# A change to a kernel

A Trainium2 kernel in raw Bass. Each change is traced through the code before it is run; then its result is given, and at the end why.

## The inputs

The reference program's inputs, by name, type and shape:

~~~text
x: float32 [2, 2048, 512]
ctx_1024: float32 [2, 128, 512]
mask_1xSxS2_ff0: float32 [1, 2048, 128]
L0_xattn_kernel_q: float32 [1, 1, 512, 512]
L0_xattn_kernel_k: float32 [1, 1, 512, 512]
L0_xattn_kernel_v: float32 [1, 1, 512, 512]
L0_xattn_bias_q: float32 [512]
L0_xattn_bias_k: float32 [512]
L0_xattn_bias_v: float32 [512]
L0_ffn_weight: float32 [512, 512]
L0_ffn_bias: float32 [512]
L1_xattn_W: float32 [512, 1024]
L1_xattn_b: float32 [512]
L1_ffn_Wg: float32 [512, 16]
L1_ffn_bg: float32 [16]
L1_ffn_w1: float32 [16, 512, 512]
L1_ffn_b1: float32 [16, 1]
L1_ffn_w2: float32 [16, 512, 512]
L1_ffn_b2: float32 [16, 1]
L1_ffn_w3: float32 [16, 512, 512]
L1_ffn_b3: float32 [16, 1]
~~~

## The kernel

This version passes the check below. Parts that the changes do not touch are left out, as marked.

~~~python
from collections import namedtuple
from contextlib import ExitStack
import numpy as np
import concourse.bass as bass
from concourse import mybir
F32 = mybir.dt.float32
F32R = mybir.dt.float32r
FP8 = mybir.dt.float8e4
U32 = mybir.dt.uint32
ALU = mybir.AluOpType
ACT = mybir.ActivationFunctionType
AX_X = mybir.AxisListType.X
P = 128
# ... lines 14 to 19 left out
def build(nc, io):
    B, S, D = io.x.shape
    KEYS = io.mask_t.shape[0]
    E = io.wg.shape[1]
    TOP = P
    C = D // P
    GRP = 4
    GT = GRP * P
    N = B * S // P
    G = N // GRP
    GB = G // B
    NB = D // QBLK
    SEG = G * E
    ROWS = B * E
    CB = B * KEYS
# ... lines 35 to 46 stand in the diff
    sm = namedtuple("Semaphores", sem_names)(*[ctx.enter_context(nc.semaphore(n)) for n in sem_names])
    XR = 10
    RAW = 3
    WR = 5
    sem_x = [ctx.enter_context(nc.semaphore(f"x_in{i}")) for i in range(XR)]
    sem_mask = [ctx.enter_context(nc.semaphore(f"mask_in{i}")) for i in range(2)]
    sem_seg = [ctx.enter_context(nc.semaphore(f"logits_out{i}")) for i in range(2)]
    sem_bn = [ctx.enter_context(nc.semaphore(f"sums{i}")) for i in range(4)]
    sem_x3 = [ctx.enter_context(nc.semaphore(f"x3_out{i}")) for i in range(2)]
    sem_xn4 = [ctx.enter_context(nc.semaphore(f"xn4_out{i}")) for i in range(2)]
    sem_raw = [ctx.enter_context(nc.semaphore(f"raw_in{i}")) for i in range(RAW)]
    sem_tok = [[ctx.enter_context(nc.semaphore(f"tok_in{i}{b}")) for b in range(B)] for i in range(2)]
    sem_add = [ctx.enter_context(nc.semaphore(f"added{b}")) for b in range(B)]
    top = [-(-nc.sbuf_base // 64) * 64]
    def place(name, shape, dt=F32, at=None):
        size = int(np.prod(shape[1:])) * mybir.dt.size(dt)
        off = top[0] if at is None else at
        if at is None:
            top[0] = off + -(-size // 32) * 32
        return nc.alloc_sbuf_tensor_at(name, shape, dt, offset=off)
    ident = place("ident", [P, P])
    segbase = place("segbase", [P, 1])
    bq = place("bq", [P, C])
# ... lines 70 to 75 stand in the diff
    seg = place("seg_logits", [P, GT])
    b1 = place("b1", [P, E])
# ... lines 78 to 88 left out
    wg_raw = place("wg_raw", [P, C, E])
# ... lines 90 to 93 left out
    wq_h, wq_l = place("wq_h", [P, C, D], F32R), place("wq_l", [P, C, D], F32R)
    at_wf = top[0]
    wf_h, wf_l = place("wf_h", [P, C, D], F32R), place("wf_l", [P, C, D], F32R)
    at_wc = top[0]
    wc_h, wc_l = place("wc_h", [P, C, D], F32R), place("wc_l", [P, C, D], F32R)
    k_h, k_l = place("kT_h", [P, C, CB], F32R), place("kT_l", [P, C, CB], F32R)
    v_h, v_l = place("v_h", [P, B, D], F32R), place("v_l", [P, B, D], F32R)
    mask = [place(f"mask{i}", [P, GT]) for i in range(2)]
    x_in = [place(f"x{i}", [P, D]) for i in range(XR)]
    xn1 = place("xn1", [P, D])
    q32 = [place(f"q32_{i}", [P, GT]) for i in range(2)]
    s32 = place("s32", [P, GT])
    s_h, s_l = place("s_h", [P, GT], F32R), place("s_l", [P, GT], F32R)
# ... lines 107 to 110 left out
    xT1 = [[place(f"xT1_{i}{n}", [P, C, GT], F32R) for n in "hl"] for i in range(2)]
    at_qt = top[0]
    q_h, q_l = place("qT_h", [P, C, GT], F32R), place("qT_l", [P, C, GT], F32R)
    at_x4 = top[0]
    x4_h, x4_l = place("x4T_h", [P, C, GT], F32R), place("x4T_l", [P, C, GT], F32R)
    at_ab = top[0]
# ... lines 117 to 120 left out
    at_cd = top[0]
    x2 = [place(f"x2_{i}", [P, D]) for i in range(2)]
    xn3 = place("xn3", [P, D])
    x3_h, x3_l = place("x3T_h", [P, C, P], F32R), place("x3T_l", [P, C, P], F32R)
    x3 = [place(f"x3_{i}", [P, D]) for i in range(2)]
    xn4 = [place(f"xn4_{i}", [P, D]) for i in range(2)]
# ... lines 127 to 146 stand in the diff
    pos = place("pos", [P, TOP], U32)
    pack = place("pack", [P, 2 * TOP + 1])
# ... lines 149 to 166 left out
    y = [[place(f"y{i}{b}", [P, D]) for b in range(B)] for i in range(2)]
    assert top[0] <= nc.sbuf_usable_end, (top[0], nc.sbuf_usable_end)
    def banks(*names):
# ... lines 170 to 176 stand in the diff
    def rows_on_all(v, n):
        return v.rearrange("(a n) -> a n", a=1).to_broadcast([P, n])
    def link(eng, ins, sem, chain):
        chain[0] += 1
        ins.then_inc(sem, 1)
        eng.wait_ge(sem, chain[0])
    def three_passes(pe, out, pairs):
        last = None
        n = 0
        for a_h, a_l, b_h, b_l in pairs:
            for a, b in ((a_h, b_h), (a_h, b_l), (a_l, b_h)):
                last = pe.matmul(out, a, b, start=(n == 0), stop=(n == 3 * len(pairs) - 1))
                n += 1
        return last
    def four_transposes(pe, bank, src):
        for c in range(C):
            last = pe.transpose(bank[:, c * P:(c + 1) * P], src[:, c * P:(c + 1) * P], ident[:, :])
        return last
# ... lines 195 to 198 left out
    def in4(bank):
        return bank[:, :].rearrange("p (c t) -> p c t", c=C)
    def batch(k):
        return k // (N // B)
    def cols(j):
        return slice((j % GRP) * P, (j % GRP + 1) * P)
# ... lines 205 to 207 left out
    def q_of(n):
        return n // GRP, n % GRP, n
# ... lines 210 to 215 left out
    def logits_of(k):
        g = (k - 6) // GRP
        return g if (k - 6) % GRP == 0 and 0 <= g < G else None
    def counts(order):
# ... lines 220 to 229 stand in the diff
    order += [(E - 1, 2)]
    when = {w: i for i, w in enumerate(order)}
    AHEAD = 3
    def lo_done(eng, i):
        if i < AHEAD:
            eng.wait_ge(sm.g_w, i + 1)
        else:
            eng.wait_ge(sm.d_w, i - AHEAD + 1)
    def phase1_over(eng):
        eng.wait_ge(sm.p_c, N)
        eng.wait_ge(sm.p_l, G)
        eng.wait_ge(sm.d_x3, N)
        eng.wait_ge(sm.a_l, G)
        for s in range(2):
# ... lines 244 to 255 stand in the diff
            eng.wait_ge(sm.p_y, B * (e + 1))
        else:
            eng.wait_ge(sm.p_h, 4 * e + 2 * layer + 2)
    block = ctx.enter_context(nc.Block())
    @block.sync
    def _(sp):
        def load_x(j):
            if j >= XR:
                sp.wait_ge(sm.d_x1, j - XR + 1)
            sp.dma_start(x_in[j % XR][:, :], x_tiles[j]).then_inc(sem_x[j % XR], 16)
        def load_mask(g):
            if g >= 2:
                sp.wait_ge(sm.d_s, g - 1)
            s = (g % GB) * GT
            sp.dma_start(mask[g % 2][:, :], io.mask_t[:, s:s + GT]).then_inc(sem_mask[g % 2], 16)
        x_tiles = io.x.rearrange("b (n p) d -> (b n) p d", p=P)
        out_tiles = io.out.rearrange("b (n p) d -> (b n) p d", p=P)
        xn4_tiles = io.xn4.rearrange("(n p) d -> n p d", p=P)
# ... lines 274 to 309 stand in the diff
            if k + XR < N:
                load_x(k + XR)
            g = k // GRP
            if k % GRP == 0 and 1 < g + 1 < G:
                load_mask(g + 1)
            j = k - 3
            if valid(j):
                sp.wait_ge(sm.d_x3, j + 1)
                sp.dma_start(out_tiles[j], x3[j % 2][:, :]).then_inc(sem_x3[j % 2], 16)
                sp.wait_ge(sm.a_xn4, j + 1)
                sp.dma_start(xn4_tiles[j], xn4[j % 2][:, :]).then_inc(sem_xn4[j % 2], 16)
            g = logits_of(k - 1)
            if g is not None:
                sp.wait_ge(sm.a_l, g + 1)
                first = g // GB * E * GB + g % GB
                sp.dma_start(seg[first:first + (E - 1) * GB + 1:GB, :], lt[:, :]).then_inc(sem_seg[g % 2], 16)
        def load_raw(i):
            e, layer = order[i]
            if i >= RAW:
                sp.wait_ge(sm.a_w, i - RAW + 1)
                lo_done(sp, i - RAW)
            sp.dma_start(w_raw[i % RAW][:, :, :], chunked(io.w[layer][e])).then_inc(sem_raw[i % RAW], 16)
# ... lines 332 to 334 left out
        sp.wait_ge(sm.k_top, 1)
        sp.wait_ge(sm.a_soft, 1)
        sp.dma_start(cand[:, :, :], pack[:, :]).then_inc(sm.k_cand, 16)
# ... lines 338 to 340 left out
    def _(pe):
# ... lines 342 to 344 left out
        def t1(j):
            pe.wait_ge(sm.a_xn1, j + 1)
            if j == 0:
# ... lines 348 to 356 stand in the diff
            if j >= 1:
                pe.wait_ge(sm.d_lo4, j)
            four_transposes(pe, ps_ta, xn4[j % 2]).then_inc(sm.p_t4, 1)
        def t2(j):
            pe.wait_ge(sm.g_xd, j + 1)
            pe.wait_ge(sm.d_lo1, min(j + 10, N))
            if j >= 1:
                pe.wait_ge(sm.d_lo2, j)
            four_transposes(pe, ps_tb, xd).then_inc(sm.p_t2, 1)
        def t3(j):
            pe.wait_ge(sm.a_xn3, j + 1)
            if j >= 2:
# ... lines 369 to 379 stand in the diff
            xh, xl = xT1[g % 2]
            e = slice(c * P, (c + 1) * P)
            three_passes(pe, ps_q[n % 2][:, :], [(wq_h[:, d, e], wq_l[:, d, e], xh[:, d, :], xl[:, d, :])
                                                 for d in range(C)]).then_inc(sm.p_q, 1)
        def scores(g):
# ... lines 385 to 391 stand in the diff
            three_passes(pe, ps_s[:, :], [(k_h[:, c, keys], k_l[:, c, keys], q_h[:, c, :], q_l[:, c, :])
# ... lines 393 to 475 stand in the diff
                ffn(k - 1)
            if valid(k + 9):
                t1(k + 9)
            if scores_of(k) is not None:
# ... lines 480 to 485 stand in the diff
                    keep_warm(4 if valid(k) else 9, wq_h, ps_q[0])
                t4(k - 3)
# ... lines 488 to 499 left out
        pe.transpose(ps[1][:, 0:ROWS], top_i[:, :], ident[0:ROWS, 0:ROWS]).then_inc(sm.k_tr, 1)
        pe.wait_ge(sm.k_out, 1)
        pe.transpose(ps[0][:, 0:ROWS], top_v[:, :], ident[0:ROWS, 0:ROWS]).then_inc(sm.k_tr, 1)
        def tokens(e):
            for b in range(B):
# ... lines 505 to 509 left out
                four_transposes(pe, ps_tok[b], tok[e % 2][:, b, :]).then_inc(sm.p_tok, 1)
# ... lines 511 to 514 left out
        def hidden(e, layer):
# ... lines 516 to 523 left out
            for pair in range(2):
# ... lines 525 to 527 left out
                for o in range(2):
                    c = 2 * pair + o
                    f = slice(c * P, (c + 1) * P)
                    last = three_passes(pe, ps_hid[n % 4][:, o * B * P:(o + 1) * B * P],
                                        [(wh[:, d, f], wl[:, d, f], xh[:, d, :], xl[:, d, :]) for d in range(C)])
                last.then_inc(sm.p_h, 1)
# ... lines 534 to 562 left out
    def _(act):
        def norm(which, j, src, dst, sem, g_sem):
# ... lines 565 to 567 left out
            act.activation(dst[:, :], src[:, :], ACT.Identity, bias=r[:, n, 2:3], scale=r[:, n, 1:2])\
                .then_inc(sem, 1)
# ... lines 570 to 621 stand in the diff
            act.wait_ge(sm.p_q, n + 1)
            if n >= 2:
                act.wait_ge(sm.g_qlo, n - 1)
            act.activation(q32[n % 2][:, :], ps_q[n % 2][:, :], ACT.Relu, bias=bq[:, c:c + 1])
            act.wait_ge(sm.p_s, g)
# ... lines 627 to 680 stand in the diff
                act.wait_ge(sm.p_c, j)
                hi(sm.a_hi3, x3_h[:, :, :], in4(ps_ta))
            g = logits_of(k - 1)
            if g is not None:
                act.wait_ge(sm.p_l, g + 1)
                if g == 0:
                    act.wait_ge(sm.c_late, LATE)
                if g >= 1:
                    act.wait_ge(sem_seg[(g - 1) % 2], 16 * ((g - 1) // 2 + 1))
                act.activation(lt[:, :], ps_s[0:E, :], ACT.Identity, bias=bg[:, 0:1]).then_inc(sm.a_l, 1)
# ... lines 691 to 705 left out
            if valid(j):
                act.wait_ge(sm.p_t4, j + 1)
                act.wait_ge(sm.p_l, j // GRP)
# ... lines 709 to 733 left out
        act.activation(eg[:, :], cand[:, :, 0], ACT.Exp, bias=gmax[:, 1:2]).then_inc(sm.a_soft, 1)
        act.wait_ge(sm.k_exp, 3)
        act.activation(ge[1][:, 0:TOP], top_v[:, :], ACT.Exp, bias=gmax[:, 1:2]).then_inc(sm.a_soft, 1)
# ... lines 737 to 741 left out
        def relu(e, layer, pair):
# ... lines 743 to 746 left out
            bias = (b1, b2)[layer][:, e:e + 1]
# ... lines 748 to 752 left out
            src = ps_hid[n % 4][:, :].rearrange("p (a t) -> p a t", a=2)
            act.activation(h_h[layer][:, 2 * pair:2 * pair + 2, :], src, ACT.Relu, bias=bias).then_inc(sm.a_h, 1)
# ... lines 755 to 772 left out
    def _(dve):
        chain = [0]
        def then(ins):
            link(dve, ins, sm.d_chain, chain)
        bn_count = [0] * 4
        def sums(which, j, src):
            dve.bn_stats(bn6[which][:, j % 2, :], src[:, :]).then_inc(sem_bn[which], 1)
# ... lines 780 to 783 left out
        def stats(which, j, src, sem):
            sums(which, j, src)
            mean_var(which, j, sem)
        def lo(sem, dst, src, hi_part):
            dve.tensor_tensor(dst, src, hi_part, ALU.subtract).then_inc(sem, 1)
        def quantise_scales(am, r75, sc, rec):
            then(dve.tensor_scalar(sc, am, r75, SCALE_FLOOR, ALU.mult, ALU.max))
# ... lines 791 to 823 stand in the diff
                am, sc, rec = (t[:, :] for t in wstat)
                then(dve.tensor_reduce(am, w, AX_X, ALU.max, apply_absolute_value=True))
                quantise_scales(am, 1.0 / FP6_MAX, sc, rec)
                then(dve.tensor_scalar(rec, rec, 1.0 / FP6_TO_FP8, None, ALU.mult))
                then(dve.tensor_scalar(sc, sc, FP6_TO_FP8, None, ALU.mult))
# ... lines 829 to 861 stand in the diff
            dve.tensor_tensor(s32[:, :], s32[:, :], mask[g % 2][:, :], ALU.add).then_inc(sm.d_s, 1)
# ... lines 863 to 904 stand in the diff
                dve.wait_ge(sem_x[j % XR], 16 * (j // XR + 1))
                dve.scalar_tensor_tensor(x1[j % 2][:, :], ps_av[:, :], 0.0, x_in[j % XR][:, :], ALU.max, ALU.add)\
# ... lines 907 to 911 left out
            if valid(j):
                dve.wait_ge(sm.p_c, j + 1)
                dve.wait_ge(sm.g_x2b, j + 1)
# ... lines 915 to 917 left out
                dve.tensor_tensor(x3[j % 2][:, :], ps_c[:, :], x2[j % 2][:, :], ALU.add).then_inc(sm.d_x3, 1)
# ... lines 919 to 928 left out
            if valid(k):
                dve.wait_ge(sm.d_amax, k + 1)
                r = rstd[1][:, k % 4, :]
                dve.wait_ge(sm.g_r2, k + 1)
                if k >= 1:
                    dve.wait_ge(sm.g_xd, k)
                dve.tensor_scalar(xs[:, :], amax[:, :], r[:, 2:3], SCALE_FLOOR, ALU.mult, ALU.max)\
                    .then_inc(sm.d_xs, 1)
                dve.wait_ge(sm.d_xs, k + 1)
                then(dve.reciprocal(xrec[:, :], xs[:, :]))
# ... lines 939 to 944 stand in the diff
                lo(sm.d_lo3, x3_l[:, :, :], in4(ps_ta), x3_h[:, :, :])
            j = k + 9
            if valid(j):
                lo1(j)
            j = k - 1
            if valid(j):
                dve.wait_ge(sm.p_f, j + 1)
                dve.wait_ge(sm.g_x1b, j + 1)
                dve.tensor_tensor(x2[j % 2][:, :], ps_f[:, :], x1[j % 2][:, :], ALU.add).then_inc(sm.d_x2, 1)
# ... lines 954 to 962 left out
            if valid(k - 3):
                j = k - 3
                dve.wait_ge(sm.a_hi4, j + 1)
                lo(sm.d_lo4, x4_l[:, :, cols(j)], in4(ps_ta), x4_h[:, :, cols(j)])
            j = k + 10
            if valid(j):
                mean_var(0, j, sm.d_st1)
# ... lines 970 to 975 stand in the diff
            now = seg if r == 0 else left[r % 3]
            eight = pack[:, 8 * r:8 * r + 8]
# ... lines 978 to 982 left out
            if r == 0:
                dve.tensor_scalar(negm[:, :], pack[:, 0:1], -1.0, None, ALU.mult).then_inc(sm.k_exp, 1)
# ... lines 985 to 988 left out
            last = now
        dve.tensor_scalar(pack[:, TOP:2 * TOP], pos[:, :], segbase[:, 0:1], None, ALU.add).then_inc(sm.k_top, 1)
        dve.wait_ge(sm.k_cand, 16)
        then(dve.tensor_reduce(gmax[:, 0:1], cand[:, :, 0], AX_X, ALU.max))
        dve.tensor_scalar(gmax[:, 1:2], gmax[:, 0:1], -1.0, None, ALU.mult).then_inc(sm.k_exp, 1)
        def put(ins):
            chain[0] += 1
            ins.then_inc(sm.d_chain, 1)
# ... lines 997 to 1007 left out
        while reach:
            def half(t, h, s=reach):
# ... lines 1010 to 1049 left out
        dve.tensor_tensor(es[:, :], eg[:, :], cand[:, :, 2 * TOP], ALU.mult).then_inc(sm.k_sum, 1)
# ... lines 1051 to 1056 left out
        dve.tensor_scalar(top_v[:, :], ge[1][:, 0:TOP], gmax[:, 3:4], None, ALU.mult).then_inc(sm.k_out, 1)
# ... lines 1058 to 1068 left out
        def hidden_lo(e, layer, pair):
            n = 4 * e + 2 * layer + pair
            dve.wait_ge(sm.a_h, n + 1)
            src = h32[n % 2][:, :].rearrange("p (a t) -> p a t", a=2)
            part = slice(2 * pair, 2 * pair + 2)
            lo(sm.d_hlo, h_l[layer][:, part, :], src, h_h[layer][:, part, :])
        def weighted(e, b):
# ... lines 1076 to 1078 left out
            dve.tensor_scalar(y[e % 2][b][:, :], ps_y[b][:, :], b3[:, e:e + 1], vals[:, b * E + e:b * E + e + 1],
                              ALU.add, ALU.mult).then_inc(sm.d_y, 1)
# ... lines 1081 to 1101 left out
    def _(pool):
        chain = [0]
        def then(ins):
            link(pool, ins, sm.g_chain, chain)
        def rstd_of(which, j, d_sem, sem):
# ... lines 1107 to 1110 left out
            if which == 1:
                pool.tensor_scalar(r[:, 2:3], r[:, 1:2], 1.0 / FP6_MAX, None, ALU.mult).then_inc(sem, 1)
            else:
                pool.tensor_scalar(r[:, 2:3], m[:, 0:1], r[:, 1:2], -1.0, ALU.mult, ALU.mult).then_inc(sem, 1)
        def lo(sem, dst, src, hi_part):
            pool.tensor_tensor(dst, src, hi_part, ALU.subtract).then_inc(sem, 1)
        pool.memset(eps_exp[:, :], -0.5).then_inc(sm.g_set, 1)
        pool.wait_ge(sm.g_set, GS["half"])
        def q_lo(g, c, n):
            pool.wait_ge(sm.a_q, n + 1)
# ... lines 1121 to 1127 stand in the diff
        rstd1(1)
        rstd1(2)
# ... lines 1130 to 1161 stand in the diff
                rstd_of(3, k - 3, sm.d_st4, sm.g_r4)
            if valid(k):
                pool.wait_ge(sm.d_xs, k + 1)
                then(pool.tensor_scalar(xs64[:, :], xs[:, :], FP6_TO_FP8, None, ALU.mult))
                pool.wait_ge(sm.d_q8, k + 1)
                pool.wait_ge(sm.p_t2, k)
                pool.tensor_tensor(blocks(xd[:, :]), blocks(q8[:, :]), spread(xs64[:, :], NB), ALU.mult)\
# ... lines 1169 to 1174 stand in the diff
            g = scores_of(k)
            if g is not None:
                s_lo(g)
# ... lines 1178 to 1191 left out
        def add(e):
# ... lines 1193 to 1217 left out
INPUTS = [
# ... lines 1219 to 1235 left out
    ("w2", "L1_ffn_w2", None),
    ("b2", "L1_ffn_b2", lambda a: a[:, 0]),
# ... lines 1238 to 1244 stand in the diff
    from concourse.bass_utils import run_bass_kernel_spmd
    nc = bacc.Bacc("TRN2", target_bir_lowering=False, num_devices=1)
    arrays, io = {}, {}
# ... lines 1248 to 1253 left out
    for name, a in arrays.items():
        io[name] = nc.dram_tensor(name, a.shape, mybir.dt.from_np(a.dtype), kind="ExternalInput").ap()
    shape = arrays["x"].shape
    io["w"] = [io["w1"], io["w2"], io["w3"]]
    io["out"] = nc.dram_tensor("out", shape, F32, kind="ExternalOutput").ap()
    io["xn4"] = nc.dram_tensor("xn4", (shape[0] * shape[1], shape[2]), F32, kind="Internal").ap()
# ... lines 1260 to 1262 left out
~~~

## The check

Each version is built for the chip and then run in the instruction-level simulator with its race detector on. The run must end, and the outputs must be finite and agree with the reference within bounds. A version can fail by a data race, a semaphore race, a deadlock, NaN or inf, wrong values, a read of memory that it has not written, or a refusal by the build. The simulator fills memory that was never written with NaN and refuses most reads of bytes that still belong to an earlier tile. The race detector takes semaphore waits and drains, with what follows from them, as order. Queue order serves between TensorE's matmuls and transposes, except in the row-tile case below; on another engine it does not order a compute instruction's write after an earlier compute instruction's read, whatever the distance. It also counts as data races, when nothing orders them, two engines on one PSUM bank and 32-partition quadrant, reads included; two matmuls from different row tiles of one tiling mode into one bank and quadrant; and two Pool instructions in which different Q7 cores both read or both write the same 16 partitions, the cores being counted from each operand's start partition. A wait on an engine's compute instruction covers its earlier compute instructions. Most reads of SBUF or PSUM bytes last written under another tensor's name are refused, padding included.

## Change 1, to the kernel above

~~~diff
--- before.py
+++ after.py
@@ -35,12 +35,12 @@
     assert D == 512 and KEYS == P and SEG == P and C == GRP and S % GT == 0
     ctx = ExitStack()
     sem_names = """
-        c_ident c_misc c_ctx c_vbias c_late c_wq c_wk c_wv c_wf c_wc1 c_wc2
+        c_ident c_misc c_wg c_ctx c_vbias c_late c_wq0 c_wq1 c_wk c_wv c_wf c_wc1 c_wc2
         a_set d_set g_set p_set d_chain g_chain
         p_av p_t1 p_t2 p_t3 p_t4 p_q p_f p_c p_s p_l
         d_x1 d_st1 d_st2 d_st3 d_st4 d_lo1 d_lo2 d_lo3 d_lo4 d_x2 d_x3 d_xs d_q8 d_amax d_s d_shi
         a_xn1 a_xc a_xn3 a_xn4 a_hi1 a_hi2 a_hi3 a_hi4 a_q a_s a_l
-        g_r1 g_r2 g_r3 g_r4 g_x1b g_xd g_qlo g_x2b g_slo
+        g_r1 g_r2 g_r3 g_r4 g_x1b g_xd g_qlo g_x2b s_lo
         k_top k_cand k_sum k_exp k_tr k_out k_pos a_soft
         a_w d_w g_w p_tok a_thi d_tlo a_h d_hlo p_h p_y d_y
     """.split()
@@ -70,6 +70,7 @@
     bk = place("bk", [P, C])
     bg = place("bg", [E, 1])
     eps_exp = place("minus_half", [P, 1])
+    warm = place("warm", [P, 1])
     fbias = place("ffn_bias", [P, D])
     cbias = place("mix_bias", [P, B, D])
     at_seg = top[0]
@@ -127,20 +128,15 @@
     assert top[0] <= nc.sbuf_usable_end, (top[0], nc.sbuf_usable_end)
     KB = 1024
     stage = [place(f"stage{i}", [P, C, D], at=at)
-             for i, at in enumerate((at_cd, at_cd + 8 * KB, at_wc, at_wc + 8 * KB))]
+             for i, at in enumerate((at_cd, at_cd + 8 * KB, at_x4 + 8 * KB, at_x4))]
     vbias = place("v_bias", [P, D], at=at_cd + 16 * KB)
-    ctx_raw = place("ctx_raw", [P, C, CB], at=at_ab)
-    ctx_h = place("ctx_h", [P, C, CB], F32R, at=at_ab + 4 * KB)
-    ctx_l = place("ctx_l", [P, C, CB], F32R, at=at_ab + 8 * KB)
-    cm_h = place("ctx_mean_h", [P, C * B, P], F32R, at=at_ab + 4 * KB)
-    cm_l = place("ctx_mean_l", [P, C * B, P], F32R, at=at_ab + 8 * KB)
-    tw_h = place("setup_w_h", [P, C, D], F32R, at=at_x4)
-    tw_l = place("setup_w_l", [P, C, D], F32R, at=at_x4 + 8 * KB)
-    wv_h = place("wv_h", [P, C, D], F32R, at=at_wf)
-    wv_l = place("wv_l", [P, C, D], F32R, at=at_wf + 8 * KB)
+    ctx_raw = place("ctx_raw", [P, C, CB], at=at_wc + 8 * KB)
+    v32 = place("v32", [P, B, D], at=at_wc + 12 * KB)
+    k32 = place("k32", [P, C, CB], at=at_ab + 4 * KB)
     wf8 = place("ffn_w_fp8", [P, C * D], FP8, at=at_lt)
     wstat = [place(f"ffn_w_stat{i}", [P, C * NB], at=at_seg + 256 * i) for i in range(3)]
-    cmean = place("ctx_mean", [P, C * B], at=at_seg + KB)
+    csum = place("ctx_sum", [P, C * B], at=at_seg + KB)
+    ccol = place("mix_mean", [P, C * B], at=at_seg + KB + 64)
     top[0] = phase_base
     left = [place(f"left{i}", [P, GT]) for i in range(3)]
     exps = place("exps", [P, GT])
@@ -170,7 +166,7 @@
         return [ctx.enter_context(nc.psum_tensor(n, [P, GT], F32)) for n in names]
     ps = banks(*[f"bank{i}" for i in range(8)])
     ps_ta, ps_tb, ps_q, ps_av, ps_f, ps_c, ps_s = ps[0], ps[1], ps[2:4], ps[4], ps[5], ps[6], ps[7]
-    ps_wf = (ps_ta, ps_av, ps_f, ps_c)
+    ps_wf = (ps_f, ps_av, ps_ta, ps_c)
     ps_tok, ps_hid, ps_y = ps[0:2], ps[2:6], ps[6:8]
     def chunked(w):
         return w.rearrange("(c p) n -> p c n", p=P)
@@ -220,10 +216,10 @@
         at = {what: n + 1 for n, what in enumerate(order.split())}
         at["all"] = len(order.split())
         return at
-    A = counts("wq ctx wk wv k k wc2 cm wf wf wf wf wc1")
-    V = counts("wq ctx wk wg mean k k wf8 v v wf wf wf wf cm wc2 bias bias")
-    T = counts("k k v v wf wf wf wf mix mix")
-    GS = counts("half wv wf wc1")
+    A = counts("wq0 k0 wq1 k1 k2 k3 v0 wf0 wf1 wf2 wf3 wc1 col v1")
+    V = counts("mean wq0 wq1 k01 k23 wf8 va0 v0 wf0 wf1 wf2 wf3 va1 v1 wc1 bias0 bias1 wg")
+    T = counts("k0 k1 k2 k3 v0 wf0 wf1 wf2 wf3 v1 col row0 row1")
+    GS = counts("half wf")
     order = [(0, 0), (0, 1)]
     for e in range(1, E):
         order += [(e, 0), (e - 1, 2), (e, 1)]
@@ -244,12 +240,8 @@
             eng.wait_ge(sem_x3[s], 16 * (N // 2))
             eng.wait_ge(sem_xn4[s], 16 * (N // 2))
             eng.wait_ge(sem_seg[s], 16 * (G // 2))
-    def setup_over(eng):
-        eng.wait_ge(sm.a_set, A["all"])
-        eng.wait_ge(sm.d_set, V["all"])
-        eng.wait_ge(sm.p_set, T["all"])
-    def w1_split(eng):
-        eng.wait_ge(sm.g_set, GS["all"])
+    def bank1(j):
+        return ps_ta if j in (1, 3) else ps_tb
     def used(eng, i):
         e, layer = order[i]
         if layer == 2:
@@ -274,36 +266,36 @@
         load_x(0)
         sp.dma_start(ident[:, :], io.ident).then_inc(sm.c_ident, 16)
         load_x(1)
-        sp.dma_start(stage[0][:, :, :], chunked(io.wq)).then_inc(sm.c_wq, 16)
+        load_x(2)
+        load_x(3)
         sp.dma_start(ctx_raw[:, :, :], chunked(io.ctx_t)).then_inc(sm.c_ctx, 16)
-        load_x(2)
         sp.dma_start(stage[1][:, :, :], chunked(io.wk)).then_inc(sm.c_wk, 16)
+        sp.dma_start(bk[:, :], io.bk).then_inc(sm.c_misc, 16)
         sp.dma_start(bq[:, :], io.bq).then_inc(sm.c_misc, 16)
-        sp.dma_start(bk[:, :], io.bk).then_inc(sm.c_misc, 16)
-        sp.dma_start(wg_raw[:, :, :], chunked(io.wg)).then_inc(sm.c_misc, 16)
-        load_x(3)
+        sp.dma_start(stage[0][:, 0:2, :], chunked(io.wq)[:, 0:2, :]).then_inc(sm.c_wq0, 16)
+        sp.dma_start(stage[0][:, 2:4, :], chunked(io.wq)[:, 2:4, :]).then_inc(sm.c_wq1, 16)
         load_x(4)
-        sp.dma_start(stage[2][:, :, :], chunked(io.wv)).then_inc(sm.c_wv, 16)
-        sp.dma_start(vbias[:, :], rows_on_all(io.bv, D)).then_inc(sm.c_vbias, 16)
         load_x(5)
         sp.dma_start(stage[3][:, :, :], chunked(io.wf)).then_inc(sm.c_wf, 16)
         load_x(6)
         load_x(7)
+        sp.dma_start(stage[2][:, :, :], chunked(io.wv)).then_inc(sm.c_wv, 16)
+        sp.dma_start(vbias[:, :], rows_on_all(io.bv, D)).then_inc(sm.c_vbias, 16)
         load_mask(0)
-        sp.wait_ge(sm.a_set, A["wq"])
-        sp.wait_ge(sm.d_set, V["wq"])
+        sp.wait_ge(sm.a_set, A["wq1"])
+        sp.wait_ge(sm.d_set, V["wq1"])
         sp.dma_start(stage[0][:, :, :], chunked(io.wc_t[0:D, :])).then_inc(sm.c_wc1, 16)
-        sp.wait_ge(sm.a_set, A["wk"])
-        sp.wait_ge(sm.d_set, V["wk"])
-        sp.dma_start(stage[1][:, :, :], chunked(io.wc_t[D:2 * D, :])).then_inc(sm.c_wc2, 16)
         load_x(8)
         load_x(9)
-        load_mask(1)
-        sp.dma_start(bg[:, :], io.bg).then_inc(sm.c_late, 16)
-        sp.dma_start(segbase[:, :], io.segbase).then_inc(sm.c_late, 16)
+        sp.wait_ge(sm.p_set, T["k3"])
+        sp.dma_start(stage[1][:, :, :], chunked(io.wc_t[D:2 * D, :])).then_inc(sm.c_wc2, 16)
         sp.dma_start(fbias[:, :], rows_on_all(io.bf, D)).then_inc(sm.c_late, 16)
         for b in range(B):
             sp.dma_start(cbias[:, b, :], rows_on_all(io.bc, D)).then_inc(sm.c_late, 16)
+        load_mask(1)
+        sp.dma_start(wg_raw[:, :, :], chunked(io.wg)).then_inc(sm.c_wg, 16)
+        sp.dma_start(bg[:, :], io.bg).then_inc(sm.c_late, 16)
+        sp.dma_start(segbase[:, :], io.segbase).then_inc(sm.c_late, 16)
         for dst, src in ((b1, io.b1), (b2, io.b2), (b3, io.b3)):
             sp.dma_start(dst[:, :], rows_on_all(src, E)).then_inc(sm.c_late, 16)
         for k in range(0, LAST + 1):
@@ -348,9 +340,11 @@
                 pe.wait_ge(sm.c_ident, 16)
             if j >= 10:
                 pe.wait_ge(sm.d_lo2, j - 9)
-            elif j >= 1:
+            elif j >= 5:
                 pe.wait_ge(sm.d_lo1, j)
-            four_transposes(pe, ps_tb, xn1).then_inc(sm.p_t1, 1)
+            elif j >= 2:
+                pe.wait_ge(sm.d_lo1, j - 1)
+            four_transposes(pe, bank1(j), xn1).then_inc(sm.p_t1, 1)
         def t4(j):
             pe.wait_ge(sm.a_xn4, j + 1)
             pe.wait_ge(sm.d_lo3, min(j + 2, N))
@@ -369,11 +363,13 @@
                 pe.wait_ge(sm.d_lo4, j - 1)
             elif j >= 1:
                 pe.wait_ge(sm.d_lo3, j)
+            else:
+                pe.wait_ge(sm.d_set, V["va1"])
             four_transposes(pe, ps_ta, xn3).then_inc(sm.p_t3, 1)
         def q_chunk(g, c, n):
             if n == 0:
-                pe.wait_ge(sm.a_set, A["wq"])
-                pe.wait_ge(sm.d_set, V["wq"])
+                pe.wait_ge(sm.a_set, A["wq1"])
+                pe.wait_ge(sm.d_set, V["wq1"])
             pe.wait_ge(sm.d_lo1, GRP * (g + 1))
             if n >= 2:
                 pe.wait_ge(sm.a_q, n - 1)
@@ -385,7 +381,9 @@
             b = g // GB
             pe.wait_ge(sm.g_qlo, GRP * (g + 1))
             if g == 0:
-                pe.wait_ge(sm.d_set, V["v"])
+                pe.wait_ge(sm.d_set, V["k23"])
+            if g == 1:
+                pe.wait_ge(sm.d_set, V["bias1"])
             pe.wait_ge(sm.a_s, g)
             pe.wait_ge(sm.a_l, max(0, g - 1))
             keys = slice(b * KEYS, (b + 1) * KEYS)
@@ -393,83 +391,103 @@
                                           for c in range(C)]).then_inc(sm.p_s, 1)
         def attend(j):
             g, b = j // GRP, batch(j)
-            pe.wait_ge(sm.g_slo, g + 1)
+            pe.wait_ge(sm.s_lo, g + 1)
             pe.wait_ge(sm.d_x1, j)
+            if j == 0:
+                pe.wait_ge(sm.d_set, V["wf1"])
+            if j == N // B:
+                pe.wait_ge(sm.d_set, V["v1"])
             three_passes(pe, ps_av[:, :], [(s_h[:, cols(j)], s_l[:, cols(j)], v_h[:, b, :], v_l[:, b, :])])\
                 .then_inc(sm.p_av, 1)
         def ffn(j):
             pe.wait_ge(sm.d_lo2, j + 1)
             pe.wait_ge(sm.d_x2, j)
+            if j == 0:
+                pe.wait_ge(sm.d_set, V["wf3"])
+                pe.wait_ge(sm.a_set, A["col"])
             three_passes(pe, ps_f[:, :], [(xd_h[:, d, :], xd_l[:, d, :], wf_h[:, d, :], wf_l[:, d, :])
                                           for d in range(C)]).then_inc(sm.p_f, 1)
         def mix(j):
             pe.wait_ge(sm.d_lo3, j + 1)
             pe.wait_ge(sm.d_x3, j)
+            if j == 0:
+                pe.wait_ge(sm.d_set, V["bias0"])
             three_passes(pe, ps_c[:, :], [(x3_h[:, d, :], x3_l[:, d, :], wc_h[:, d, :], wc_l[:, d, :])
                                           for d in range(C)]).then_inc(sm.p_c, 1)
         def logits(g):
             pe.wait_ge(sm.d_lo4, GRP * (g + 1))
+            if g == 0:
+                pe.wait_ge(sm.d_set, V["wg"])
             pe.wait_ge(sm.a_s, min(g + 2, G))
             pe.wait_ge(sm.a_l, g)
             three_passes(pe, ps_s[0:E, :], [(wg_h[:, d, :], wg_l[:, d, :], x4_h[:, d, :], x4_l[:, d, :])
                                             for d in range(C)]).then_inc(sm.p_l, 1)
         def keys():
-            pe.wait_ge(sm.a_set, A["wk"])
-            pe.wait_ge(sm.d_set, V["wk"])
+            pe.wait_ge(sm.c_ctx, 16)
+            pe.wait_ge(sm.c_wk, 16)
             for c in range(C):
                 e = slice(c * P, (c + 1) * P)
                 out = (ps_av, ps_f)[c // 2][:, (c % 2) * CB:(c % 2 + 1) * CB]
-                last = three_passes(pe, out, [(tw_h[:, d, e], tw_l[:, d, e], ctx_h[:, d, :], ctx_l[:, d, :])
-                                              for d in range(C)])
-                if c % 2:
-                    last.then_inc(sm.p_set, 1)
-        def values():
-            pe.wait_ge(sm.a_set, A["wv"])
-            pe.wait_ge(sm.g_set, GS["wv"])
-            for b in range(B):
-                keys = slice(b * KEYS, (b + 1) * KEYS)
-                three_passes(pe, (ps_c, ps_s)[b][:, :],
-                             [(ctx_h[:, d, keys], ctx_l[:, d, keys], wv_h[:, d, :], wv_l[:, d, :])
-                              for d in range(C)]).then_inc(sm.p_set, 1)
+                for d in range(C):
+                    last = pe.matmul(out, stage[1][:, d, e], ctx_raw[:, d, :], start=(d == 0), stop=(d == C - 1))
+                last.then_inc(sm.p_set, 1)
+        def values(b):
+            pe.wait_ge(sm.c_wv, 16)
+            if b == 1:
+                pe.wait_ge(sm.d_set, V["wf2"])
+            keys = slice(b * KEYS, (b + 1) * KEYS)
+            for d in range(C):
+                last = pe.matmul((ps_c, ps_ta)[b][:, :], ctx_raw[:, d, keys], stage[2][:, d, :],
+                                 start=(d == 0), stop=(d == C - 1))
+            last.then_inc(sm.p_set, 1)
         def ffn_weights():
             pe.wait_ge(sm.g_set, GS["wf"])
-            pe.wait_ge(sm.d_set, V["v"])
+            pe.wait_ge(sm.a_set, A["k3"])
             for kc in range(C):
+                if kc == 3:
+                    pe.wait_ge(sm.d_set, V["va0"])
                 for oc in range(C):
                     last = pe.transpose(ps_wf[kc][:, oc * P:(oc + 1) * P],
                                         stage[3][:, oc, kc * P:(kc + 1) * P], ident[:, :])
                 last.then_inc(sm.p_set, 1)
-        def mean_mix():
-            pe.wait_ge(sm.a_set, A["wc2"])
-            pe.wait_ge(sm.d_set, V["wc2"])
+        def mean_columns():
+            pe.wait_ge(sm.c_wc2, 16)
+            pe.wait_ge(sm.d_set, V["wf0"])
+            for o in range(C):
+                for d in range(C):
+                    last = pe.matmul(ps_f[:, o * B:(o + 1) * B], stage[1][:, d, o * P:(o + 1) * P],
+                                     csum[:, d * B:(d + 1) * B], start=(d == 0), stop=(d == C - 1))
+            last.then_inc(sm.p_set, 1)
+        def mean_rows():
+            pe.wait_ge(sm.a_set, A["col"])
+            pe.wait_ge(sm.d_set, V["wf3"])
             for b in range(B):
-                three_passes(pe, (ps_av, ps_f)[b][:, :],
-                             [(cm_h[:, d * B + b, :], cm_l[:, d * B + b, :], tw_h[:, d, :], tw_l[:, d, :])
-                              for d in range(C)]).then_inc(sm.p_set, 1)
+                for o in range(C):
+                    last = pe.transpose((ps_c, ps_s)[b][:, o * P:(o + 1) * P],
+                                        ccol[:, o * B + b:o * B + b + 1].to_broadcast([P, P]), ident[:, :])
+                last.then_inc(sm.p_set, 1)
         t1(0)
         t1(1)
         t1(2)
         t1(3)
+        keys()
         q_chunk(*q_of(0))
         q_chunk(*q_of(1))
         t1(4)
-        keys()
         q_chunk(*q_of(2))
         t1(5)
         q_chunk(*q_of(3))
-        values()
         t1(6)
-        ffn_weights()
+        values(0)
         t1(7)
         scores(0)
+        ffn_weights()
         q_chunk(*q_of(4))
+        attend(0)
+        values(1)
+        mean_columns()
         t1(8)
-        mean_mix()
-        setup_over(pe)
-        attend(0)
         for k in range(LAST + 1):
-            if k == 1:
-                w1_split(pe)
             if valid(k - 2):
                 t3(k - 2)
             if valid(k - 1):
@@ -480,6 +498,8 @@
                 scores(scores_of(k))
             if q_units(k):
                 q_chunk(*q_units(k))
+            if k == 1:
+                mean_rows()
             if valid(k - 3):
                 if not q_units(k):
                     pe.wait_ge(sm.a_q, N)
@@ -570,52 +590,38 @@
         def hi(sem, dst, src):
             act.activation(dst, src, ACT.Copy).then_inc(sem, 1)
         def setup(what):
-            if what == "wq":
-                act.wait_ge(sm.c_wq, 16)
-                hi(sm.a_set, wq_h[:, :, :], stage[0][:, :, :])
-            if what == "ctx":
-                act.wait_ge(sm.c_ctx, 16)
-                hi(sm.a_set, ctx_h[:, :, :], ctx_raw[:, :, :])
-            if what == "wk":
-                act.wait_ge(sm.c_wk, 16)
-                hi(sm.a_set, tw_h[:, :, :], stage[1][:, :, :])
-            if what == "k":
+            if what in ("wq0", "wq1"):
+                half = slice(0, 2) if what == "wq0" else slice(2, 4)
+                act.wait_ge(sm.c_wq0 if what == "wq0" else sm.c_wq1, 16)
+                hi(sm.a_set, wq_h[:, half, :], stage[0][:, half, :])
+            if what in ("k0", "k1", "k2", "k3"):
                 act.wait_ge(sm.c_misc, CONSTS)
-                kt = s32[:, :].rearrange("p (a t) -> p a t", a=2)
-                for c in range(C):
-                    act.wait_ge(sm.p_set, T["k"] - 1 + c // 2)
-                    if c == 2:
-                        act.wait_ge(sm.d_set, V["k"] - 1)
-                    ins = act.activation(kt[:, c % 2, :], (ps_av, ps_f)[c // 2][:, (c % 2) * CB:(c % 2 + 1) * CB],
-                                         ACT.Relu, bias=bk[:, c:c + 1])
-                    if c % 2:
-                        ins.then_inc(sm.a_set, 1)
-            if what == "wv":
-                act.wait_ge(sm.c_wv, 16)
-                hi(sm.a_set, wv_h[:, :, :], stage[2][:, :, :])
-            if what == "cm":
-                act.wait_ge(sm.d_set, V["mean"])
-                act.wait_ge(sm.p_set, T["v"])
-                hi(sm.a_set, cm_h[:, :, :], cmean[:, :].unsqueeze(2).to_broadcast([P, C * B, P]))
-            if what == "wf":
-                for kc in range(C):
-                    act.wait_ge(sm.p_set, T["wf"] - C + 1 + kc)
-                    hi(sm.a_set, wf_h[:, kc, :], ps_wf[kc][:, :])
+                act.wait_ge(sm.p_set, T[what])
+                c = int(what[1])
+                src = (ps_av, ps_f)[c // 2][:, (c % 2) * CB:(c % 2 + 1) * CB]
+                act.activation(k32[:, c, :], src, ACT.Relu, bias=bk[:, c:c + 1])
+                act.activation(k_h[:, c, :], src, ACT.Relu, bias=bk[:, c:c + 1]).then_inc(sm.a_set, 1)
+            if what in ("v0", "v1"):
+                b = int(what[1])
+                act.wait_ge(sm.d_set, V["va0" if b == 0 else "va1"])
+                act.activation(v_h[:, b, :], v32[:, b, :], ACT.Relu).then_inc(sm.a_set, 1)
+            if what in ("wf0", "wf1", "wf2", "wf3"):
+                act.wait_ge(sm.p_set, T[what])
+                kc = int(what[2])
+                hi(sm.a_set, wf_h[:, kc, :], ps_wf[kc][:, :])
             if what == "wc1":
                 act.wait_ge(sm.c_wc1, 16)
-                act.wait_ge(sm.g_set, GS["wv"])
                 hi(sm.a_set, wc_h[:, :, :], stage[0][:, :, :])
-            if what == "wc2":
-                act.wait_ge(sm.c_wc2, 16)
-                act.wait_ge(sm.p_set, T["k"])
-                hi(sm.a_set, tw_h[:, :, :], stage[1][:, :, :])
+            if what == "col":
+                act.wait_ge(sm.p_set, T["col"])
+                act.activation(ccol[:, :], ps_f[:, 0:C * B], ACT.Copy, scale=1.0 / KEYS).then_inc(sm.a_set, 1)
         def norm1(j):
             act.wait_ge(sm.p_t1, j)
             norm(0, j, x_in[j % XR], xn1, sm.a_xn1, sm.g_r1)
         def hi1(j):
             act.wait_ge(sm.p_t1, j + 1)
             act.wait_ge(sm.p_q, max(0, GRP * (j // GRP - 1)))
-            hi(sm.a_hi1, xT1[j // GRP % 2][0][:, :, cols(j)], in4(ps_tb))
+            hi(sm.a_hi1, xT1[j // GRP % 2][0][:, :, cols(j)], in4(bank1(j)))
         def q_relu(g, c, n):
             if n == 0:
                 act.wait_ge(sm.c_misc, CONSTS)
@@ -627,54 +633,57 @@
             act.activation(q_h[:, c, :], ps_q[n % 2][:, :], ACT.Relu, bias=bq[:, c:c + 1]).then_inc(sm.a_q, 1)
         def s_relu(g):
             act.wait_ge(sm.p_s, g + 1)
-            act.wait_ge(sm.g_slo, g)
-            if g == 0:
-                act.wait_ge(sm.d_set, V["v"])
+            act.wait_ge(sm.s_lo, g)
             act.activation(s32[:, :], ps_s[:, :], ACT.Relu, scale=float(D) ** -0.5).then_inc(sm.a_s, 1)
+        act.wait_ge(sm.g_set, GS["half"])
+        act.activation(warm[:, :], eps_exp[:, :], ACT.Identity, scale=1.0)
         norm1(0)
+        norm1(1)
         hi1(0)
-        norm1(1)
-        setup("wq")
+        norm1(2)
         hi1(1)
-        norm1(2)
-        setup("ctx")
+        norm1(3)
         hi1(2)
-        norm1(3)
         hi1(3)
+        setup("wq0")
+        setup("k0")
+        setup("wq1")
+        setup("k1")
+        setup("k2")
+        setup("k3")
+        q_relu(*q_of(0))
         norm1(4)
-        setup("wk")
-        q_relu(*q_of(0))
-        setup("wv")
         q_relu(*q_of(1))
         hi1(4)
         norm1(5)
-        setup("k")
         q_relu(*q_of(2))
         hi1(5)
         norm1(6)
         q_relu(*q_of(3))
-        setup("wc2")
-        setup("cm")
         hi1(6)
         norm1(7)
-        setup("wf")
+        hi1(7)
+        setup("v0")
+        s_relu(0)
+        setup("wf0")
+        setup("wf1")
+        setup("wf2")
+        setup("wf3")
         setup("wc1")
-        hi1(7)
+        q_relu(*q_of(4))
         norm1(8)
-        s_relu(0)
-        q_relu(*q_of(4))
-        hi1(8)
-        norm1(9)
-        setup_over(act)
         for k in range(LAST + 1):
-            if k == 1:
-                w1_split(act)
             j = k
             if valid(j):
                 act.wait_ge(sm.d_st2, j + 1)
                 act.wait_ge(sm.d_q8, j)
                 act.activation(xc[:, :], x1[j % 2][:, :], ACT.Identity, bias=mv[1][:, j % 4, 0:1], scale=-1.0)\
                     .then_inc(sm.a_xc, 1)
+            if k == 0:
+                setup("col")
+                hi1(8)
+                norm1(9)
+                setup("v1")
             j = k - 2
             if valid(j):
                 act.wait_ge(sm.p_t3, j + 1)
@@ -791,33 +800,27 @@
             then(dve.reciprocal(rec, sc))
         def setup(what):
             if what == "wg":
-                dve.wait_ge(sm.c_misc, CONSTS)
+                dve.wait_ge(sm.c_wg, 16)
                 then(dve.tensor_copy(wg_h[:, :, :], wg_raw[:, :, :]))
                 lo(sm.d_set, wg_l[:, :, :], wg_raw[:, :, :], wg_h[:, :, :])
-            if what == "wq":
-                dve.wait_ge(sm.a_set, A["wq"])
-                lo(sm.d_set, wq_l[:, :, :], stage[0][:, :, :], wq_h[:, :, :])
-            if what == "ctx":
-                dve.wait_ge(sm.a_set, A["ctx"])
-                lo(sm.d_set, ctx_l[:, :, :], ctx_raw[:, :, :], ctx_h[:, :, :])
-            if what == "wk":
-                dve.wait_ge(sm.a_set, A["wk"])
-                lo(sm.d_set, tw_l[:, :, :], stage[1][:, :, :], tw_h[:, :, :])
-            if what == "k":
-                kt = s32[:, :].rearrange("p (a t) -> p a t", a=2)
-                for h in range(2):
-                    dve.wait_ge(sm.a_set, A["k"] - 1 + h)
-                    then(dve.tensor_copy(k_h[:, 2 * h:2 * h + 2, :], kt))
-                    lo(sm.d_set, k_l[:, 2 * h:2 * h + 2, :], kt, k_h[:, 2 * h:2 * h + 2, :])
-            if what == "v":
+            if what in ("wq0", "wq1"):
+                half = slice(0, 2) if what == "wq0" else slice(2, 4)
+                dve.wait_ge(sm.a_set, A[what])
+                lo(sm.d_set, wq_l[:, half, :], stage[0][:, half, :], wq_h[:, half, :])
+            if what in ("k01", "k23"):
+                half = slice(0, 2) if what == "k01" else slice(2, 4)
+                dve.wait_ge(sm.a_set, A["k1" if what == "k01" else "k3"])
+                lo(sm.d_set, k_l[:, half, :], k32[:, half, :], k_h[:, half, :])
+            if what in ("va0", "va1"):
+                b = int(what[2])
                 dve.wait_ge(sm.c_vbias, 16)
-                for b in range(B):
-                    dve.wait_ge(sm.p_set, T["v"] - 1 + b)
-                    dve.wait_ge(sm.d_set, V["v"] - B + b)
-                    then(dve.tensor_tensor(s32[:, :], (ps_c, ps_s)[b][:, :], vbias[:, :], ALU.add))
-                    then(dve.tensor_scalar(s32[:, :], s32[:, :], 0.0, None, ALU.max))
-                    then(dve.tensor_copy(v_h[:, b, :], s32[:, :]))
-                    lo(sm.d_set, v_l[:, b, :], s32[:, :], v_h[:, b, :])
+                dve.wait_ge(sm.p_set, T["v0" if b == 0 else "v1"])
+                dve.tensor_tensor(v32[:, b, :], (ps_c, ps_ta)[b][:, :], vbias[:, :], ALU.add).then_inc(sm.d_set, 1)
+            if what in ("v0", "v1"):
+                b = int(what[1])
+                dve.wait_ge(sm.a_set, A[what])
+                dve.scalar_tensor_tensor(v_l[:, b, :], v32[:, b, :], 0.0, v_h[:, b, :], ALU.max, ALU.subtract)\
+                    .then_inc(sm.d_set, 1)
             if what == "wf8":
                 dve.wait_ge(sm.c_wf, 16)
                 w = stage[3][:, :, :].rearrange("p c (n k) -> p (c n) k", k=QBLK)
@@ -829,33 +832,30 @@
                 dve.tensor_tensor(wf8[:, :].rearrange("p (n k) -> p n k", k=QBLK), w, spread(rec, C * NB),
                                   ALU.mult, saturate=False)\
                     .then_inc(sm.d_set, 1)
-            if what == "wf":
-                for kc in range(C):
-                    dve.wait_ge(sm.a_set, A["wf"] - C + 1 + kc)
-                    lo(sm.d_set, wf_l[:, kc, :], ps_wf[kc][:, :], wf_h[:, kc, :])
+            if what in ("wf0", "wf1", "wf2", "wf3"):
+                kc = int(what[2])
+                dve.wait_ge(sm.a_set, A[what])
+                lo(sm.d_set, wf_l[:, kc, :], ps_wf[kc][:, :], wf_h[:, kc, :])
             if what == "mean":
-                then(dve.tensor_reduce(cmean[:, :], ctx_raw[:, :, :].rearrange("p c (b t) -> p (c b) t", b=B),
-                                       AX_X, ALU.add))
-                dve.tensor_scalar(cmean[:, :], cmean[:, :], 1.0 / KEYS, None, ALU.mult).then_inc(sm.d_set, 1)
-            if what == "cm":
-                dve.wait_ge(sm.a_set, A["cm"])
-                lo(sm.d_set, cm_l[:, :, :], cmean[:, :].unsqueeze(2).to_broadcast([P, C * B, P]), cm_h[:, :, :])
-            if what == "wc2":
-                dve.wait_ge(sm.a_set, A["wc2"])
-                lo(sm.d_set, tw_l[:, :, :], stage[1][:, :, :], tw_h[:, :, :])
-            if what == "bias":
+                dve.wait_ge(sm.c_ctx, 16)
+                dve.tensor_reduce(csum[:, :], ctx_raw[:, :, :].rearrange("p c (b t) -> p (c b) t", b=B),
+                                  AX_X, ALU.add).then_inc(sm.d_set, 1)
+            if what == "wc1":
+                dve.wait_ge(sm.a_set, A["wc1"])
+                lo(sm.d_set, wc_l[:, :, :], stage[0][:, :, :], wc_h[:, :, :])
+            if what in ("bias0", "bias1"):
+                b = int(what[4])
                 dve.wait_ge(sm.c_late, LATE)
-                for b in range(B):
-                    dve.wait_ge(sm.p_set, T["mix"] - 1 + b)
-                    dve.tensor_tensor(cbias[:, b, :], (ps_av, ps_f)[b][:, :], cbias[:, b, :], ALU.add)\
-                        .then_inc(sm.d_set, 1)
+                dve.wait_ge(sm.p_set, T["row0" if b == 0 else "row1"])
+                dve.tensor_tensor(cbias[:, b, :], (ps_c, ps_s)[b][:, :], cbias[:, b, :], ALU.add)\
+                    .then_inc(sm.d_set, 1)
         def stats1(j):
             dve.wait_ge(sem_x[j % XR], 16 * (j // XR + 1))
             stats(0, j, x_in[j % XR], sm.d_st1)
         def lo1(j):
             i = j // GRP % 2
             dve.wait_ge(sm.a_hi1, j + 1)
-            lo(sm.d_lo1, xT1[i][1][:, :, cols(j)], in4(ps_tb), xT1[i][0][:, :, cols(j)])
+            lo(sm.d_lo1, xT1[i][1][:, :, cols(j)], in4(bank1(j)), xT1[i][0][:, :, cols(j)])
         def s_mask(g):
             dve.wait_ge(sm.a_s, g + 1)
             dve.wait_ge(sem_mask[g % 2], 16 * (g // 2 + 1))
@@ -863,42 +863,42 @@
             dve.wait_ge(sm.d_s, g + 1)
             dve.wait_ge(sm.p_av, GRP * g)
             dve.tensor_copy(s_h[:, :], s32[:, :]).then_inc(sm.d_shi, 1)
+        def s_lo_first():
+            dve.wait_ge(sm.d_shi, 1)
+            lo(sm.s_lo, s_l[:, :], s32[:, :], s_h[:, :])
         stats1(0)
         stats1(1)
+        stats1(2)
+        stats1(3)
         lo1(0)
-        stats1(2)
-        setup("wq")
         lo1(1)
-        stats1(3)
-        setup("ctx")
         lo1(2)
+        lo1(3)
+        setup("mean")
+        setup("wq0")
+        setup("wq1")
+        setup("k01")
         stats1(4)
-        lo1(3)
-        setup("wk")
+        setup("k23")
         stats1(5)
-        setup("wg")
+        lo1(4)
+        setup("wf8")
         stats1(6)
-        setup("mean")
-        lo1(4)
+        lo1(5)
         stats1(7)
-        setup("k")
-        setup("wf8")
-        lo1(5)
-        setup("v")
         lo1(6)
-        setup("wf")
+        setup("va0")
+        lo1(7)
+        setup("v0")
+        s_mask(0)
+        s_lo_first()
+        setup("wf0")
+        setup("wf1")
+        setup("wf2")
+        setup("wf3")
         stats1(8)
-        setup("cm")
-        lo1(7)
-        setup("wc2")
-        s_mask(0)
-        lo1(8)
         stats1(9)
-        setup("bias")
-        setup_over(dve)
         for k in range(LAST + 1):
-            if k == 1:
-                w1_split(dve)
             j = k
             if valid(j):
                 dve.wait_ge(sm.p_av, j + 1)
@@ -939,6 +939,9 @@
                 then(dve.tensor_scalar(xrq[:, :], xrec[:, :], r[:, 1:2], -1.0 / FP6_TO_FP8, ALU.mult, ALU.mult))
                 dve.tensor_tensor(blocks(q8[:, :]), blocks(xc[:, :]), spread(xrq[:, :], NB), ALU.mult, saturate=False)\
                     .then_inc(sm.d_q8, 1)
+            if k == 0:
+                setup("va1")
+                lo1(8)
             j = k - 2
             if valid(j):
                 dve.wait_ge(sm.a_hi3, j + 1)
@@ -970,6 +973,13 @@
             if valid(k):
                 dve.wait_ge(sm.a_hi2, k + 1)
                 lo(sm.d_lo2, xd_l[:, :, :], in4(ps_tb), xd_h[:, :, :])
+            if k == 0:
+                setup("v1")
+                setup("wc1")
+            if k == 1:
+                setup("bias0")
+                setup("bias1")
+                setup("wg")
         phase1_over(dve)
         last = seg
         for r in range(TOP // 8):
@@ -1121,7 +1131,7 @@
             lo(sm.g_qlo, q_l[:, c, :], q32[n % 2][:, :], q_h[:, c, :])
         def s_lo(g):
             pool.wait_ge(sm.d_shi, g + 1)
-            lo(sm.g_slo, s_l[:, :], s32[:, :], s_h[:, :])
+            lo(sm.s_lo, s_l[:, :], s32[:, :], s_h[:, :])
         def rstd1(j):
             rstd_of(0, j, sm.d_st1, sm.g_r1)
         rstd1(0)
@@ -1130,32 +1140,27 @@
         rstd1(3)
         rstd1(4)
         rstd1(5)
+        q_lo(*q_of(0))
+        q_lo(*q_of(1))
         rstd1(6)
-        q_lo(*q_of(0))
-        pool.wait_ge(sm.a_set, A["wv"])
-        lo(sm.g_set, wv_l[:, :, :], stage[2][:, :, :], wv_h[:, :, :])
-        q_lo(*q_of(1))
+        q_lo(*q_of(2))
         rstd1(7)
-        q_lo(*q_of(2))
+        q_lo(*q_of(3))
         pool.wait_ge(sm.d_set, V["wf8"])
         w = stage[3][:, :, :].rearrange("p c (n k) -> p (c n) k", k=QBLK)
         pool.tensor_tensor(w, wf8[:, :].rearrange("p (n k) -> p n k", k=QBLK), spread(wstat[1][:, :], C * NB),
                            ALU.mult).then_inc(sm.g_set, 1)
-        q_lo(*q_of(3))
         rstd1(8)
-        s_lo(0)
         rstd1(9)
-        pool.wait_ge(sm.a_set, A["wc1"])
-        pool.wait_ge(sm.p_set, T["wf"])
-        lo(sm.g_set, wc_l[:, :, :], stage[0][:, :, :], wc_h[:, :, :])
         q_lo(*q_of(4))
-        setup_over(pool)
         for k in range(LAST + 1):
             if valid(k):
                 rstd_of(1, k, sm.d_st2, sm.g_r2)
             if valid(k - 2):
                 j = k - 2
                 pool.wait_ge(sm.a_xn3, j + 1)
+                if j == 0:
+                    pool.wait_ge(sm.d_set, V["bias1"])
                 pool.tensor_tensor(x2[j % 2][:, :], x2[j % 2][:, :], cbias[:, batch(j), :], ALU.add)\
                     .then_inc(sm.g_x2b, 1)
             if valid(k - 3):
@@ -1169,6 +1174,8 @@
                     .then_inc(sm.g_xd, 1)
             if valid(k):
                 pool.wait_ge(sm.a_xc, k + 1)
+                if k == 0:
+                    pool.wait_ge(sm.c_late, LATE)
                 pool.tensor_tensor(x1[k % 2][:, :], x1[k % 2][:, :], fbias[:, :], ALU.add).then_inc(sm.g_x1b, 1)
             if valid(k - 1):
                 rstd_of(2, k - 1, sm.d_st3, sm.g_r3)
@@ -1238,7 +1245,7 @@
     ("w3", "L1_ffn_w3", None),
     ("b3", "L1_ffn_b3", lambda a: a[:, 0]),
 ]
-CONSTS = 16 * 3
+CONSTS = 16 * 2
 LATE = 16 * 8
 def kernel(**inputs):
     import concourse.bacc as bacc
~~~

### Trace

1. Hunks in order.
- Semaphores: adds c_wg, c_wq0, c_wq1; g_slo becomes s_lo.
- Adds `warm` [P,1].
- stage[2] moves to at_x4+8K, stage[3] to at_x4. ctx_raw sits at at_wc+8K, v32 at at_wc+12K (both inside wc_l), k32 at at_ab+4K. csum and ccol sit in seg.
- ps_wf becomes banks (5,4,0,6).
- New count tables A, V, T, GS.
- setup_over and w1_split are removed; bank1(j) gives bank 0 for j=1,3.
- SP load order changes.
- PE: t1, t3, q_chunk, scores, attend, ffn, mix, logits get new waits; keys, values, mean_columns, mean_rows are fp32 matmuls and transposes.
- ACT, DVE and Pool setup is rewritten and reordered; s_lo(0) moves to DVE.
- CONSTS becomes 32.

2. Counts. ACT increments a_set in the order wq0 k0 wq1 k1 k2 k3 v0 wf0..3 wc1 col v1, which matches A (1..14). DVE: mean wq0 wq1 k01 k23 wf8 va0 v0 wf0..3 va1 v1 wc1 bias0 bias1 wg, which matches V (1..18). PE: k0..k3 =1..4, v0=5, wf0..3=6..9, v1=10, col=11, row0/1=12,13, which matches T. c_misc has two DMAs (bk, bq) = 32 = CONSTS. c_late: fbias, B cbias, bg, segbase, three b = 6+B; LATE=128 gives B=2, so CB=256. All agree.

3. keys() and its readers, run by hand. `out = (ps_av, ps_f)[c // 2][:, (c % 2) * CB:(c % 2 + 1) * CB]`.
- c=0: bank 4, columns 0:256, then p_set=1.
- c=1: bank 4, columns 256:512, then p_set=2.
- c=2: bank 5, 0:256, p_set=3. c=3: bank 5, 256:512, p_set=4.

Before the change the increment came only `if c % 2`, after a whole bank was written. Now `last.then_inc(sm.p_set, 1)` fires for every c.
ACT setup("k0") has `act.wait_ge(sm.c_misc, CONSTS)` and `act.wait_ge(sm.p_set, T[what])` with T["k0"]=1, then reads `src` = bank 4, columns 0:256, all 128 partitions.

4. Is the k0 read of bank 4 ordered against the c=1 matmuls into bank 4? The c=1 matmuls carry no wait: keys() waits only c_ctx and c_wk, at its top. So PE does not wait for ACT. For the other direction, ACT's earlier waits before k0 are p_t1 up to 4 (hi1(3), t1(3) precedes keys), `act.wait_ge(sm.p_q, max(0, ...))` = 0, g_set 1, c_wq0, c_misc, and those in norm (lines 565 to 567 left out; they concern the statistics of tiles 0 to 3). c_wq0 and c_misc are DMAs that SP issues before its first wait, so they carry no PE order. Pool's rstd1(0..3) follow DVE stats1(0..3), which precede every DVE wait on keys. Nothing therefore places p_set=2 before the k0 activations. The Trainium skill, page "PSUM — Partial Sum Buffer", states that a TensorE write and a ScalarE read on one bank and quadrant collide even at disjoint columns. The check counts two engines on one bank and quadrant as a data race. The pair is unordered on every schedule.

5. The second bank repeats it. setup("k2") waits p_set≥3 and reads bank 5 while c=3 writes bank 5. ACT passes setup("wq1") and k1 before it, with c_wq1 and p_set≥2 only. No wait reaches 4 before k2's read. A second race of the same kind.

6. Does anything fail before step 4? Build first. fp32 matmul with stage[1] and ctx_raw, both F32, moving size 256 or 512, output within one bank: legal sizes. mean_columns writes 2 fp32 columns per group from csum slices [128,2]; each group is closed before the next start, and a start clears bits, not data, so finished columns stay. mean_rows transposes a `to_broadcast([P, P])` operand; the Trainium skill does not say whether a zero-step transpose input is refused. SBUF grows by 32 bytes for `warm`; the total cannot be formed. Semaphores rise by two.

7. Early run. `warm` reads eps_exp after `act.wait_ge(sm.g_set, GS["half"])`, the memset's increment. norm1(1) waits p_t1≥1 before overwriting xn1. t1(0) bank 1, t1(1) bank 0 with no wait (first use), t1(2) bank 1 waits d_lo1≥1, t1(3) bank 0 waits d_lo1≥2, t1(4) bank 1 waits d_lo1≥3 (lo1(2), last reader of bank 1), t1(5) waits d_lo1≥5. lo1 follows hi1 by a_hi1, so ACT and DVE do not share the bank at once. These close.

8. Deadlock before k0? PE: t1(0..3), keys need only DMAs, a_xn1 and, for t1(2) and t1(3), d_lo1≥1 and d_lo1≥2. ACT order norm1(0), norm1(1), hi1(0), ... needs rstd1 from Pool and stats1 from DVE, both ahead of lo1(0). ACT reaches k0 without a cycle. q_chunk(0) waits A["wq1"]=3, behind k0, which needs only p_set≥1. No cycle here.

9. Remaining places, briefly.
- k_l reads k32 after a_set k1/k3; the increment on the second activation covers the first.
- values(0) writes bank 6, read by va0 after T["v0"]; ffn_weights kc=3 waits V["va0"]. kc=0,1 (banks 5, 4) wait A["k3"]. kc=2 (bank 0) follows lo1(3) through q_chunk's d_lo1≥4.
- attend(0) waits V["wf1"] for bank 4; values(1) waits V["wf2"] for bank 0; mean_columns waits V["wf0"] for bank 5; ffn(0) waits A["col"].
- wc_l overlays ctx_raw and v32. DVE's setup("wc1") follows va1's wait T["v1"], which covers PE reads of ctx_raw, and setup("v1")'s wait A["v1"]. But DVE's own v1 instruction reads v32 directly before the wc_l write, and wc1 waits only A["wc1"]; no d_set wait lies between. Queue order does not order a write after a read on DVE, so this is a further, later race.
- s_lo: DVE gives the first increment, Pool the later ones after d_shi≥2, which follows a_s≥2, which follows `act.wait_ge(sm.s_lo, g)`. The increments are ordered.
- stage[1] reload waits T["k3"]; stage[0] reload waits A and V "wq1".

10. Weighing. Counts agree and no cycle or certain build refusal precedes keys(). The first certain fault is the ScalarE read of bank 4 in setup("k0"), released at p_set=1 while the c=1 matmuls into the same bank are unordered; bank 5 and the v32/wc_l overlay follow. The version is expected to fail by a data race, a PSUM bank conflict.

Verdict before the run: it fails with a data race (chance of passing: 3 in 100).

### Result

The version failed with a data race.

~~~text
PsumBankConflict: PSUM bank conflict (core 0): Activation READ(bank4) and the earlier PE WRITE(bank4) both use PSUM bank 4, partitions 0-31, and nothing orders them: the earlier instruction is PE instruction #24 and engine Activation is only synchronized with PE instructions through #20.
Prior Instruction I-622 :  PE Matmult out=[dt.float32@bank4_set+256:[[512, 128], [1, 256]]] in=[dt.float32@ctx_raw_142_set+768:[[1024, 128], [1, 256]], dt.float32@stage1_138_set+1664:[[2048, 128], [1, 128]]] start_tensor_calc=False stop_tensor_calc=True tile_size=(128, 128) tile_position=(0, 0)  update:S[p_set]++1
Current Instruction I-5739 : ACT Activation wait:S[p_set]>=1 out=[dt.float32@k32_144_set:[[1024, 128], [1, 256]]] in=[dt.float32@bank4_set:[[512, 128], [1, 256]], dt.float32@bk_52_set:[[4, 128], [1, 1]], 1, 0] func=ActivationFunctionType.Relu 
~~~

## Trying a fix

Steps 3 and 4 found it: PE #24, the c=1 matmul at `bank4_set+256`, is unordered with the Activation read released by `p_set>=1`; synchronization reaches only #20. Step 5's bank 5 twin and step 9's `v32`/`wc_l` overlay are mended too. Each needs a later wait.

~~~diff
--- before.py
+++ after.py
@@ -597,5 +597,5 @@
             if what in ("k0", "k1", "k2", "k3"):
                 act.wait_ge(sm.c_misc, CONSTS)
-                act.wait_ge(sm.p_set, T[what])
+                act.wait_ge(sm.p_set, T["k1" if what in ("k0", "k1") else "k3"])
                 c = int(what[1])
                 src = (ps_av, ps_f)[c // 2][:, (c % 2) * CB:(c % 2 + 1) * CB]
@@ -843,4 +843,5 @@
             if what == "wc1":
                 dve.wait_ge(sm.a_set, A["wc1"])
+                dve.wait_ge(sm.d_set, V["v1"])
                 lo(sm.d_set, wc_l[:, :, :], stage[0][:, :, :], wc_h[:, :, :])
             if what in ("bias0", "bias1"):
~~~

ACT now reads bank 4 after p_set 2 and bank 5 after 4. `keys()` waits for nothing from ACT, so no cycle arises, and later writers of both banks already wait for the reads. DVE's d_set is 14 once `v1` ends, so the new wait is met and orders `wc_l` after the `v32` reads. No count or space changes. The left-out `scores_of` and the overlays whose placement is not printed remain the main risk. Chance of passing: 77 in 100.

The patched version passed the check.

The run confirms that the patched version passes in the simulator; it was not run on a chip. The bank waits cure the fault. They give up the overlap of `k0` with chunk c=1 and of `k2` with c=3. Restoring the increment `if c % 2`, with table `T` and the waits that use it recounted, is another place to mend; it was not tried here. The wait on `V["v1"]` was not tested alone, so its need is not proven.

## Why change 1 failed

The deciding rule stands in the message and in the Trainium skill, "PSUM — Partial Sum Buffer": two engines must be kept apart per bank and quadrant, even at disjoint columns. Before the change, `keys()` incremented `if c % 2`, after a whole bank was written.

A chip would be harmed whenever the two accesses overlap in time: the same page gives `PSUM_COLLISION`, status 1004, and wrong read data (not run on a chip).

The trace in hindsight. Steps 3 and 4 decided it, and they hold. Step 4's remark that the left-out lines of `norm` concern the statistics of tiles was a guess; the message bears out what the step needed, that they give no order past the c=0 matmuls. Step 8 leans on the same lines. Step 6 left the SBUF total and the `to_broadcast([P, P])` transpose open; the version built and ran, which settles both for the build, and the patched version keeps both unchanged and agrees with the reference in the simulator. The bank 5 race of step 5 and the `v32`/`wc_l` race of step 9 were not run alone; the patched version adds a wait for each, on `T["k3"]` and on `V["v1"]`.

To carry over. When a change makes a TensorE increment finer so that a reader starts earlier, map each count to its PSUM bank and check every matmul into that bank and quadrant, not only those into the columns that are read: each must be covered by the count that the reader waits for, or be ordered after the read.
